# A change to a kernel

A Trainium2 kernel in raw Bass. Each change is traced through the code before it is run; then its result is given, and at the end why.

## The inputs

The reference program's inputs, by name, type and shape:

~~~text
x: float32 [6250, 128]
src: int32 [100000]
dst: int32 [100000]
L0_gnn_W: float32 [128, 128]
L0_gnn_att_src: float32 [8, 16]
L0_gnn_att_dst: float32 [8, 16]
L0_gnn_bias: float32 [128]
L0_gnn_bn_gamma: float32 [128]
L0_gnn_bn_beta: float32 [128]
L1_gnn_W: float32 [128, 128]
L1_gnn_b: float32 [128]
L1_gnn_gamma: float32 [128]
L1_gnn_beta: float32 [128]
L2_gnn_W_pre: float32 [256, 128]
L2_gnn_b_pre: float32 [128]
L2_gnn_W_post: float32 [1664, 128]
L2_gnn_b_post: float32 [128]
L2_gnn_W_lin: float32 [128, 128]
L2_gnn_b_lin: float32 [128]
L2_gnn_gamma: float32 [128]
L2_gnn_beta: float32 [128]
L3_gnn_W_l: float32 [128, 128]
L3_gnn_b_l: float32 [128]
L3_gnn_W_r: float32 [128, 128]
L3_gnn_b_r: float32 [128]
L3_gnn_att: float32 [128]
L3_gnn_bias: float32 [128]
~~~

## The kernel

This version passes the check below. Parts that the changes do not touch are left out, as marked.

~~~python
import concourse.bass as bass
from concourse import mybir
from contextlib import ExitStack
import math
F32, I32, BF16 = mybir.dt.float32, mybir.dt.int32, mybir.dt.bfloat16
ALU, ACT, AX = mybir.AluOpType, mybir.ActivationFunctionType, mybir.AxisListType
P = 128
D = 128
N = 6250
E = 100000
TILES = -(-N // P)
LAST = N - (TILES - 1) * P
# ... lines 13 to 22 left out
HEADS, HF = 8, 16
LN_EPS = BN_EPS = STD_EPS = 1e-5
# ... lines 25 to 31 left out
RING = 16
# ... lines 33 to 48 left out
    sb("ones", [P, P], F32)
    sb("mhalf", [P, P], F32)
# ... lines 51 to 53 left out
    sb("rows", [65, SPAD], I32)
    g["tile_row"], g["slot_row"] = g["rows"][0:1, :], g["rows"][32:33, :]
    g["pick_row"] = g["rows"][64:65, 0:4 * GROUPS]
    sb("rs_out", [P, TILES], F32)
    sb("cnt", [P, TILES], F32)
    sb("X", [P, TILES, D], F32)
# ... lines 60 to 69 left out
    sb("W3", [D, 2 * D + 1], F32)
    sb("b3", [P, 2 * D + 1], F32)
# ... lines 72 to 90 left out
def wait(eng, sem, value):
    if isinstance(value, int) and value <= 0:
        return
    eng.wait_ge(sem, value)
# ... lines 95 to 148 left out
def build_steps(nc, g, x, src, dst, w, H0, XPA, lo_f, hi_f):
    with ExitStack() as ctx:
        def sb(name, shape, dt):
            return ctx.enter_context(nc.sbuf_tensor(name, shape, dt))
        sem = Semaphores(nc, g, "")
        CN = 3
# ... lines 155 to 168 left out
        before = sb("before", [P, IT, SPAD], BF16)
# ... lines 170 to 197 left out
        rstd = sb("rstd", [P, TILES], F32)
        nmr = sb("nmr", [P, TILES], F32)
        HT = sb("HT", [P, 2, CN * P], F32)
# ... lines 201 to 240 left out
        counted = sem("counted")
# ... lines 242 to 245 left out
        turned = sem("turned")
# ... lines 247 to 269 left out
        with nc.Block() as block:
            @block.gpsimd
            def _(pool):
# ... lines 273 to 293 left out
                for i in range(NRT):
                    rows = rstd[:, root_tiles(i)]
# ... lines 296 to 298 left out
                    pool.tensor_tensor(rows, rows, g["mhalf"][:, 0:rows.shape[1]], ALU.pow).then_inc(n_root, 1)
            @block.sync
            def _(sp):
# ... lines 302 to 322 left out
                rows = x[0:whole_tiles, :].rearrange("(t p) d -> p t d", p=P)
# ... lines 324 to 326 left out
                sp.dma_start(g["X"][0:LAST, TILES - 1, :], x[whole_tiles:N, :]).then_inc(x_in[4], 16)
# ... lines 328 to 383 left out
            def _(dve):
# ... lines 385 to 449 left out
                V.tensor_scalar(first_of[:], g["iota_row"][:, 0:HEADS], -float(HF), g["iota_col"][:], ALU.mult, ALU.add).then_inc(ab_done, 1)
# ... lines 451 to 453 left out
                V.scalar_tensor_tensor(own_head[:], first_of[:], float(HF), own_head[:], ALU.is_lt, ALU.mult).then_inc(ab_done, 1)
                dve.wait_ge(ab_done, 3)
                V.tensor_scalar(AB[:, 0:HEADS], own_head[:], att01[:, 0:1], None, ALU.mult)
                V.tensor_scalar(AB[:, HEADS:2 * HEADS], own_head[:], att01[:, 1:2], None, ALU.mult).then_inc(ab_done, 1)
# ... lines 458 to 465 left out
                V.tensor_tensor(locp[:], ef[:, :, P:2 * P], V_tile, ALU.subtract).then_inc(turned, 1)
                dve.wait_ge(turned, 1)
                V.tensor_scalar(v[:], locp[:], 0.0, None, ALU.is_ge).then_inc(turned, 1)
                dve.wait_ge(turned, 2)
                V.scalar_tensor_tensor(v2[:], locp[:], float(P), v[:], ALU.is_lt, ALU.mult).then_inc(turned, 1)
                row_shift(2)
                dve.wait_ge(turned, 3)
# ... lines 473 to 484 left out
                V.tensor_tensor(v[:], key[:], key[:, :, 0:1].to_broadcast([P, IT, P]), ALU.is_equal).then_inc(first_step, 1)
                dve.wait_ge(first_step, 3)
                V.tensor_tensor(v[:], v[:], carried_own[:].unsqueeze(2).to_broadcast([P, IT, P]), ALU.mult).then_inc(first_step, 1)
# ... lines 488 to 508 left out
                for k in range(IT):
                    dve.wait_ge(counted, 2 + k)
# ... lines 511 to 519 left out
            def _(pe):
# ... lines 521 to 529 left out
                ins.then_inc(counted, 1)
# ... lines 531 to 548 left out
                nc.tensor.matmul(ps_t[:, 2, 0:2 * HEADS], WT[:], AB[:], start=True, stop=True).then_inc(w_product, 1)
# ... lines 550 to 558 left out
                for k in range(IT):
# ... lines 560 to 563 left out
                    ins.then_inc(counted, 1)
                pe.wait_ge(v_done, 20 + IT)
        sem.retire()
def per_feature(v, tiles=TILES):
    return v.unsqueeze(1).to_broadcast([P, tiles, v.shape[1]])
class ResidualNorm:
    def __init__(self, nc, g, ctx, name, norm, ch, products, rows_ring, residual=True):
        self.nc, self.g, self.ch, self.residual = nc, g, ch, residual
        self.n = -(-TILES // ch)
        self.R = rows_ring
        def sb(n, shape, dt=F32):
            return ctx.enter_context(nc.sbuf_tensor(name + n, shape, dt))
        self.sem = sem = Semaphores(nc, g, name)
# ... lines 577 to 579 left out
        self.cmv = sb("cmv", [P, 2])
        self.ccol = sb("ccol", [P, 1])
        self.scl = sb("scl", [P, 1])
        self.shf = sb("shf", [P, 1])
        self.rs = sb("rs", [P, TILES, 6])
        self.mv = sb("mv", [P, TILES, 2])
        self.rstd = sb("rstd", [P, TILES])
        self.nmr = sb("nmr", [P, TILES])
        self.H = sb("H", [P, rows_ring, ch, D])
        self.TB = ctx.enter_context(nc.psum_tensor(name + "TB", [P, 2, 512], F32))
        self.TP = None
        if products:
            self.HT = sb("HT", [P, 2, ch, P])
            self.TP = ctx.enter_context(nc.psum_tensor(name + "TP", [P, 2, 512], F32))
        self.ut_turned = sem("ut_turned")
        self.ut_in = sem("ut_in")
        self.col_stats = sem("col_stats")
        self.col_mean = sem("col_mean")
        self.col_var = sem("col_var")
        self.col_root = sem("col_root")
        self.col_step = sem("col_step")
        self.col_ready = sem("col_ready")
        self.applied = sem("applied")
        self.tb_done = sem("tb_done")
        self.x_in = sem("x_in")
        self.row_stats = sem("row_stats")
        self.row_var = sem("row_var")
        self.scaled = sem("scaled")
        self.root = sem("root")
        self.nmr_done = sem("nmr_done")
        self.h_done = sem("h_done")
        self.xh_done = sem("xh_done")
        self.turned = sem("turned")
# ... lines 613 to 618 stand in the diff
        return min((j + 1) * self.ch, TILES) - j * self.ch
    def cols(self, j):
        return slice(j * self.ch * P, min((j + 1) * self.ch, TILES) * P)
    def columns_in(self, act, j, bias):
# ... lines 623 to 625 left out
    def column_stats(self, dve, j):
        lo = j * self.ch * P
        dve.wait_ge(self.ut_in, j + 1)
        self.nc.vector.bn_stats(self.cs[:, j, :], self.UT[:, lo:min(N, lo + self.ch * P)]).then_inc(self.col_stats, 1)
    def column_scale(self, dve):
        V = self.nc.vector
        dve.wait_ge(self.col_stats, self.n)
        V.bn_aggr(self.cmv[:], self.cs[:].rearrange("p k s -> p (k s)")).then_inc(self.col_mean, 1)
        dve.wait_ge(self.col_root, 1)
        V.tensor_tensor(self.scl[:], self.ccol[:], self.gamma, ALU.mult).then_inc(self.col_step, 1)
        dve.wait_ge(self.col_step, 1)
        V.scalar_tensor_tensor(self.shf[:], self.cmv[:, 0:1], -1.0, self.scl[:], ALU.mult, ALU.mult).then_inc(self.col_step, 1)
        dve.wait_ge(self.col_step, 2)
        V.tensor_tensor(self.shf[:], self.shf[:], self.beta, ALU.add).then_inc(self.col_ready, 1)
    def column_root(self, pool):
        pool.wait_ge(self.col_mean, 1)
        pool.tensor_scalar(self.ccol[:], self.cmv[:, 1:2], 1.0, BN_EPS, ALU.mult, ALU.add).then_inc(self.col_var, 1)
        pool.wait_ge(self.col_var, 1)
        pool.tensor_tensor(self.ccol[:], self.ccol[:], self.g["mhalf"][:, 0:1], ALU.pow).then_inc(self.col_root, 1)
    def apply(self, act, j):
        act.wait_ge(self.col_ready, 1)
        cols = self.UT[:, self.cols(j)]
        self.nc.scalar.activation(cols, cols, ACT.Relu, bias=self.shf[:], scale=self.scl[:]).then_inc(self.applied, 1)
    def back(self, pe, j, rows=None):
        pe.wait_ge(self.applied, j + 1)
        wait(pe, self.x_in, j - 1)
        for u in range(self.width(j)):
            t = j * self.ch + u
            out, column = self.TB[:, j % 2, u * P:(u + 1) * P], self.UT[:, t * P:(t + 1) * P]
            if rows is None:
                ins = self.nc.tensor.transpose(out, column, self.g["eye"][:])
            else:
                self.nc.tensor.matmul(out, column, self.g["eye"][:], start=True, stop=False)
                ins = self.nc.tensor.matmul(out, self.g["eye"][:], rows[:, t, :], start=False, stop=True)
        ins.then_inc(self.tb_done, 1)
    def add(self, dve, j):
        X = self.g["X"][:, self.tiles(j), :].rearrange("p t d -> p (t d)")
        dve.wait_ge(self.tb_done, j + 1)
        self.nc.vector.tensor_tensor(X, self.TB[:, j % 2, 0:self.width(j) * P], X, ALU.add).then_inc(self.x_in, 1)
    def statistics(self, dve, j):
        V = self.nc.vector
        t0 = j * self.ch
        dve.wait_ge(self.x_in, j + 1)
        for u in range(self.width(j)):
            ins = V.bn_stats(self.rs[:, t0 + u, :], self.g["X"][:, t0 + u, :])
        ins.then_inc(self.row_stats, 1)
        dve.wait_ge(self.row_stats, j + 1)
        for u in range(self.width(j)):
            ins = V.bn_aggr(self.mv[:, t0 + u, :], self.rs[:, t0 + u, :])
        ins.then_inc(self.row_var, 1)
    def row_root(self, pool, j):
        rstd = self.rstd[:, self.tiles(j)]
        pool.wait_ge(self.row_var, j + 1)
        pool.tensor_scalar(rstd, self.mv[:, self.tiles(j), 1], 1.0, LN_EPS, ALU.mult, ALU.add).then_inc(self.scaled, 1)
        pool.wait_ge(self.scaled, j + 1)
        pool.tensor_tensor(rstd, rstd, self.g["mhalf"][:, 0:self.width(j)], ALU.pow).then_inc(self.root, 1)
    def shift(self, dve, j):
        dve.wait_ge(self.root, j + 1)
        self.nc.vector.scalar_tensor_tensor(self.nmr[:, self.tiles(j)], self.mv[:, self.tiles(j), 0], -1.0, self.rstd[:, self.tiles(j)],
                                            ALU.mult, ALU.mult).then_inc(self.nmr_done, 1)
    def normalise(self, act, j):
# ... lines 687 to 702 stand in the diff
        for u in range(self.width(j)):
            ins = self.nc.tensor.transpose(self.TP[:, j % 2, u * P:(u + 1) * P], self.H[:, j % self.R, u, :], self.g["eye"][:])
# ... lines 705 to 714 stand in the diff
    def then(self, ins):
        ins.then_inc(self.sem, 1)
        self.n = self.n + 1
        self.eng.wait_ge(self.sem, self.n)
# ... lines 719 to 721 left out
def onehot_rows(nodes, loc, k):
    return (nodes[:].unsqueeze(1).to_broadcast([P, GROUP, P]),
            loc[:, bass.ds(k * GROUP, GROUP)].unsqueeze(2).to_broadcast([P, GROUP, P]))
def gat_pass(nc, g, table, XPA, ACC, lo_f, hi_f):
    heads, hd, AC = HEADS, HF, ACC.shape[2]
    own_slope, destination = XPA[:, :, D:D + heads], XPA[:, :, D + heads:D + 2 * heads]
    WC = D + heads
    ROWS = GROUP * heads
    CHANGES = GROUP + 2
    with ExitStack() as ctx:
        def sb(n, shape, dt=F32):
            return ctx.enter_context(nc.sbuf_tensor("e_" + n, shape, dt))
        def ps(n, shape):
            return ctx.enter_context(nc.psum_tensor("e_" + n, shape, F32))
        sem = Semaphores(nc, g, "e_")
# ... lines 737 to 757 left out
        own = sb("own", [ROWS, P])
# ... lines 759 to 761 left out
        R = sb("R", [P, heads])
# ... lines 763 to 775 left out
        PP = ps("PP", [P, 512])
        scores = ET[0:ROWS, 0:P]
        before, beyond = ET[0:ROWS, 192:193], ET[0:ROWS, 200:201]
# ... lines 779 to 784 left out
        weight = PP[:, 0:ROWS].rearrange("p (s h) -> p s h", h=heads)
# ... lines 786 to 826 left out
        counted = sem("counted")
# ... lines 828 to 831 left out
        with nc.Block() as block:
# ... lines 833 to 844 left out
            def _(sp):
                clear_retired(g, sp)
                def body(k, i, b):
# ... lines 848 to 855 left out
                    for t, row in ((MS, "row_start"), (ME, "row_end"), (MF, "row_first")):
                        steps = g[row][bass.ds(k * SLOTS, SLOTS)].rearrange("(s e) -> s e", e=P)
                        sp.dma_start(t[:, c, :], steps.partition_broadcast(heads)).then_inc(masks_in[c], 16)
                in_groups_of_four(sp, body)
            @block.scalar
            def _(act):
                def node_slots(k, i, b):
# ... lines 863 to 865 left out
                    nc.scalar.activation(SQ[:], LR[:, c, :], ACT.Square, bias=g["iota_col"][:], scale=-1.0).then_inc(sq_done, 1)
                    wait_alone(act, sq_done, k + 1, stood)
                    wait_alone(act, dp_done, k - 1, stood)
                    nc.scalar.activation(ST[:, c, :], SQ[:], ACT.Relu, bias=g["ones"][:, 0:1], scale=-1.0).then_inc(st_done, 1)
                def squares(k, b, steps):
                    if steps[0] == 0:
                        nc.scalar.copy(LOC[:, b, :], g["loc"][:, bass.ds(k * GROUP, GROUP)]).then_inc(loc_in, 1)
# ... lines 873 to 894 left out
                nc.scalar.activation(ACC[:].rearrange("p t c -> p (t c)"), g["ones"][:, 0:1].to_broadcast([P, TILES * AC]), ACT.Copy,
                                     scale=0.0).then_inc(acc_done, 1)
# ... lines 897 to 912 left out
            def _(dve):
# ... lines 914 to 998 left out
                def rescale(k, tiles):
                    dve.wait_ge(r_done, k + 1)
                    dve.wait_ge(acc_done, CHANGES * k + 1)
                    for cols in (slice(0, D), slice(D, WC)):
                        rows = ACC[:, bass.ds(tiles[0], 1), cols].rearrange("p o (h f) -> p (o h) f", h=heads)
# ... lines 1004 to 1047 left out
                V.tensor_scalar(g["rs_out"][:], HIST[:, 0:TILES], 1.0, None, ALU.max).then_inc(degrees, 1)
# ... lines 1049 to 1093 left out
                nc.tensor.matmul(OUT[:, 2, 0:GROUPS], g["ones"][0:1, :], g["loc"][0:1, 0:STEPS].rearrange("o (k s) -> o k s", s=GROUP)[:, :, 0],
                                 start=True, stop=True).then_inc(step_nodes, 1)
# ... lines 1096 to 1131 left out
def gatv2_pass(nc, g, table, minus_xr, ACC, att):
    AC = D + 1
    HALF = GROUP // 2
    with ExitStack() as ctx:
        def sb(n, shape, dt=F32):
            return ctx.enter_context(nc.sbuf_tensor("v_" + n, shape, dt))
        sem = Semaphores(nc, g, "v_")
        G = sb("G", [P, 4, GROUP, AC + 1])
        XR = sb("XR", [P, TILES, 3, D], BF16)
# ... lines 1141 to 1152 left out
        R = sb("R", [P, 2, GROUP])
# ... lines 1154 to 1158 left out
        own = sb("own", [GROUP, P])
# ... lines 1160 to 1168 left out
        ROWS = ctx.enter_context(nc.psum_tensor("v_ROWS", [P, 512], F32))
# ... lines 1170 to 1172 left out
        last_row, before = ROWS[0:1, 160:160 + GROUP], ROWS[0:GROUP, 192:193]
# ... lines 1174 to 1438 left out
                    ins = nc.tensor.matmul(OUT[:, h, 0:SPAD // 2], g["ones"][0:1, :], g["loc"][0:1, h * SPAD // 2:(h + 1) * SPAD // 2],
                                           start=True, stop=True)
# ... lines 1441 to 1477 left out
def sum_pass(nc, g, table, ACC, w):
    name = "s_"
    AC = D + 1
    PER = 3
    LAG = -(-(TILES - 1) // GROUP)
    with ExitStack() as ctx:
        sem = Semaphores(nc, g, name)
# ... lines 1485 to 1494 left out
        BATCHES = -(-PNA_PARTS // 4)
# ... lines 1496 to 1510 left out
        with nc.Block() as block:
# ... lines 1512 to 1520 left out
            def _(act):
# ... lines 1522 to 1524 left out
                for q in range(BATCHES):
                    width = len(batch(q))
                    turned = width + (1 if q == BATCHES - 1 else 0)
# ... lines 1528 to 1578 left out
                        ins = nc.tensor.transpose(FUSED[:, len(batch(q)) * P:(len(batch(q)) + 1) * P], g["W3"][:, 0:D], g["eye"][:])
# ... lines 1580 to 1600 left out
def moments_pass(nc, g, table, extremes, ACC):
# ... lines 1602 to 1604 left out
    with ExitStack() as ctx:
        def sb(n, shape, dt=F32):
            return ctx.enter_context(nc.sbuf_tensor(name + n, shape, dt))
        sem = Semaphores(nc, g, name)
# ... lines 1609 to 1652 left out
        with nc.Block() as block:
# ... lines 1654 to 1662 left out
            def _(sp):
                clear_retired(g, sp)
                rows = extremes.rearrange("(s p) c -> p s c", p=P)
# ... lines 1666 to 1684 left out
            def _(act):
                def minus_masks(k, i, b):
                    wait_alone(act, masks_in[b], 16 * (i + 1), stood)
                    wait_alone(act, scanned, 2 * k - 3, stood)
                    nc.scalar.activation(MN[:, b % 2], MS[:, b, :], ACT.Copy, scale=-1.0).then_inc(mn_done, 1)
# ... lines 1690 to 1693 left out
                def back(k, i, b):
                    for q in range(PAIRS):
# ... lines 1696 to 1698 left out
                        nc.scalar.copy(XB[:, b % 2, q], BK[:, q % 2, :].rearrange("p (s c) -> p s c", s=2)).then_inc(xb_done, 1)
                def onehots(k, b):
                    nc.scalar.copy(LOC[:, b % 2, :], g["loc"][:, bass.ds(k * GROUP, GROUP)]).then_inc(loc_in, 1)
# ... lines 1702 to 1708 left out
                    nc.scalar.activation(S[:, b % 2], APART[:], ACT.Relu, bias=g["ones"][:, 0:1], scale=-1.0).then_inc(s_done, 1)
# ... lines 1710 to 1715 left out
                nc.scalar.activation(ACC[:].rearrange("p t c -> p (t c)"), g["ones"][:, 0:1].to_broadcast([P, TILES * 2 * D]), ACT.Copy,
                                     scale=0.0).then_inc(acc_done, 1)
# ... lines 1718 to 1738 left out
                    V.tensor_copy(all_ones[:], g["ones"][:])
# ... lines 1740 to 1750 left out
                    c.then(V.tensor_tensor_scan(out=upto_tile[:], data0=g["ones"][:, 0:TILES], data1=sums_f[:, 1, :], initial=0.0,
                                                op0=ALU.mult, op1=ALU.add))
# ... lines 1753 to 1829 left out
def gat_to_gcn(nc, g, ACC, XPA, H0):
    with ExitStack() as ctx:
        def sb(n, shape):
            return ctx.enter_context(nc.sbuf_tensor("f0_" + n, shape, F32))
        st = ResidualNorm(nc, g, ctx, "r0_", 0, CH, False, 4)
        sem = st.sem
        T = sb("T", [P, TILES, D])
        none = sb("none", [P, TILES])
        es = XPA[:, :, D:D + HEADS]
        mx = sb("mx", [P, TILES, HEADS])
        r = sb("r", [P, TILES, HEADS])
        chain = sem("chain")
        exps = sem("exps")
        rows_scaled = sem("rows_scaled")
# ... lines 1844 to 1865 stand in the diff
            def _(act):
                act.wait_ge(chain, 6)
                nc.scalar.activation(r[:], r[:], ACT.Exp).then_inc(exps, 1)
                nc.scalar.activation(es, es, ACT.Exp).then_inc(exps, 1)
                for j in range(st.n):
                    st.columns_in(act, j, g["b0"][:])
                for j in range(st.n + 2):
                    if j < st.n:
                        st.apply(act, j)
                    if j >= 2:
                        st.normalise(act, j - 2)
            @block.tensor
# ... lines 1878 to 1883 stand in the diff
                        out = st.TB[:, j % 2, u * P:(u + 1) * P]
                        nc.tensor.matmul(out, ACC[:, t, 0:D], g["eye"][:], start=True, stop=False)
                        ins = nc.tensor.matmul(out, XPA[:, t, 0:D], g["eye"][:], start=False, stop=True)
# ... lines 1887 to 1890 left out
            def _(dve):
                V = nc.vector
                c = Count(dve, chain, 0)
                th = [P, TILES, HEADS]
                den, big = ACC[:, :, D:D + HEADS], ACC[:, :, D + HEADS:D + 2 * HEADS]
                c.then(V.tensor_scalar(none[:], ACC[:, :, D], 0.5, -BIG, ALU.is_lt, ALU.mult))
                c.then(V.tensor_tensor(r[:], big, none[:].unsqueeze(2).to_broadcast(th), ALU.add))
                c.then(V.tensor_tensor(es, es, XPA[:, :, D + HEADS:], ALU.max))
                c.then(V.tensor_tensor(mx[:], r[:], es, ALU.max))
                c.then(V.tensor_tensor(r[:], r[:], mx[:], ALU.subtract))
                c.then(V.tensor_tensor(es, es, mx[:], ALU.subtract))
                dve.wait_ge(exps, 2)
                c.then(V.tensor_tensor(mx[:], den, r[:], ALU.mult))
                c.then(V.scalar_tensor_tensor(mx[:], mx[:], SOFTMAX_EPS, es, ALU.add, ALU.add))
# ... lines 1905 to 1918 stand in the diff
                dve.wait_ge(rs_root, 1)
                for j in range(st.n + 3):
                    if j < st.n:
                        st.add(dve, j)
                        st.statistics(dve, j)
# ... lines 1924 to 1934 stand in the diff
        def sb(n, shape, dt=F32):
            return ctx.enter_context(nc.sbuf_tensor("f1_" + n, shape, dt))
        st = ResidualNorm(nc, g, ctx, "r1_", 1, CH, True, 4)
        sem = st.sem
# ... lines 1939 to 1942 left out
        rs_in = sb("rs_in", [P, TILES])
        OP = ctx.enter_context(nc.psum_tensor("f1_OP", [P, 2, 2, 512], F32))
        counted = sem("counted")
        rs_root = sem("rs_root")
        rows_scaled = sem("rows_scaled")
        a_turned = sem("a_turned")
        at_in = sem("at_in")
        b_in = sem("b_in")
        stored = sem("stored")
        with nc.Block() as block:
            @block.gpsimd
            def _(pool):
                pool.wait_ge(counted, 2)
                for j in range(st.n):
                    rs = rs_in[:, st.tiles(j)]
                    pool.tensor_tensor(rs, rs, g["mhalf"][:, 0:st.width(j)], ALU.pow).then_inc(rs_root, 1)
                st.column_root(pool)
                for j in range(st.n + 2):
                    if j < st.n:
                        st.row_root(pool, j)
                    if j >= 2:
                        st.add_rows(pool, j - 2)
            @block.sync
            def _(sp):
                clear_retired(g, sp)
                tab2, own = (g[n].rearrange("(t p) d -> p t d", p=P) for n in ("tab2", "own2"))
                for j in range(st.n):
                    tl = st.tiles(j)
                    sp.wait_ge(st.ht_in, j + 1)
# ... lines 1972 to 1974 left out
                    sp.wait_ge(st.taken, j + 1)
                    sp.dma_start(own[:, tl, :], PD[:, tl, :]).then_inc(stored, 16)
                sp.wait_ge(stored, 16 * 3 * st.n)
            @block.scalar
            def _(act):
                for j in range(st.n + 1):
                    if j < st.n:
                        act.wait_ge(a_turned, j + 1)
                        wait(act, st.ut_turned, j - 1)
                        nc.scalar.copy(AT[:, j % 2, 0:st.width(j) * P], st.TP[:, j % 2, 0:st.width(j) * P]).then_inc(at_in, 1)
                    if j >= 1:
                        st.columns_in(act, j - 1, g["b1"][:])
                for j in range(st.n + 4):
# ... lines 1988 to 1994 left out
                    if i >= 0:
                        act.wait_ge(st.product, i + 1)
                        nc.scalar.copy(B[:, st.tiles(i), :], OP[:, i % 2, 0, 0:st.width(i) * D].rearrange("p (u d) -> p u d", d=D)).then_inc(b_in, 1)
            @block.tensor
            def _(pe):
                for j in range(st.n + 1):
                    if j < st.n:
                        pe.wait_ge(rows_scaled, j + 1)
# ... lines 2003 to 2012 left out
                for j in range(st.n + 3):
# ... lines 2014 to 2018 left out
                    if i >= 0:
                        pe.wait_ge(st.ht_in, i + 1)
                        wait(pe, b_in, i - 1)
                        wait(pe, st.taken, i - 1)
                        for half in range(2):
                            for u in range(st.width(i)):
                                ins = nc.tensor.matmul(OP[:, i % 2, half, u * D:(u + 1) * D], HTF[:, i * CH + u, :],
                                                       g["W2"][:, half * D:(half + 1) * D], start=True, stop=True)
                        ins.then_inc(st.product, 1)
            @block.vector
            def _(dve):
                V = nc.vector
                V.tensor_copy(g["cnt"][:], ACC[:, :, D]).then_inc(counted, 1)
                V.tensor_scalar(rs_in[:], ACC[:, :, D], 1.0, None, ALU.max).then_inc(counted, 1)
                for j in range(st.n + 3):
                    if j < st.n:
                        rows = ACC[:, st.tiles(j), 0:D]
                        dve.wait_ge(rs_root, j + 1)
                        V.tensor_tensor(rows, rows, rs_in[:, st.tiles(j)].unsqueeze(2).to_broadcast([P, st.width(j), D]),
                                        ALU.mult).then_inc(rows_scaled, 1)
                    if j >= 3:
                        st.column_stats(dve, j - 3)
                st.column_scale(dve)
                for j in range(st.n + 4):
# ... lines 2043 to 2048 left out
                    if i >= 0:
                        dve.wait_ge(st.product, i + 1)
                        V.tensor_tensor(PD[:, st.tiles(i), :], OP[:, i % 2, 1, 0:st.width(i) * D].rearrange("p (u d) -> p u d", d=D),
                                        per_feature(g["b_pre"][:], st.width(i)), ALU.add).then_inc(st.taken, 1)
        sem.retire()
def pna_to_gatv2(nc, g, ACC, XR):
    CP = 3
    RING = 5
    PARTS = 13
    URING = 3
    with ExitStack() as ctx:
        def sb(n, shape, dt=F32):
            return ctx.enter_context(nc.sbuf_tensor("f2_" + n, shape, dt))
        st = ResidualNorm(nc, g, ctx, "r2_", 2, CP, True, 3, residual=False)
        sem = st.sem
        mean, sq, T = ACC[:, :, 0:D], ACC[:, :, D:2 * D], ACC[:, :, 0:D + 1]
        OWN = sb("OWN", [P, RING, CP, D])
# ... lines 2066 to 2075 left out
        OP = ctx.enter_context(nc.psum_tensor("f2_OP", [P, 4, 512], F32))
        chain = sem("chain")
# ... lines 2078 to 2082 left out
        scaled = sem("scaled2")
# ... lines 2084 to 2091 left out
        hp_in = sem("hp_in")
        p_product = sem("p_product")
        t0_in = sem("t0_in")
        second = sem("second")
# ... lines 2096 to 2101 stand in the diff
            def _(pool):
                for j in range(st.n):
                    if j >= RING:
                        pool.wait_ge(p_turned, upto[j - RING])
                    for u in range(st.width(j)):
                        t = j * CP + u
# ... lines 2108 to 2115 stand in the diff
                own = g["own2"].rearrange("(t p) d -> p t d", p=P)
                for j in range(st.n):
                    w = st.width(j)
                    if j >= RING:
# ... lines 2120 to 2122 left out
                    sp.dma_start(OWN[:, j % RING, 0:w, :], own[:, st.tiles(j), :]).then_inc(own_in[j % RING], 16)
                    sp.dma_start(HR[:, j % RING, 0:w * P], g["ht2"][:, st.cols(j)]).then_inc(hr_in[j % RING], 16)
                rows = g["tab3"].rearrange("(t p) d -> p t d", p=P)
                for j in range(st.n):
                    sp.wait_ge(st.taken, j + 1)
                    sp.dma_start(rows[:, st.tiles(j), :], T[:, st.tiles(j), :]).then_inc(stored, 16)
                sp.wait_ge(stored, 16 * st.n)
            @block.scalar
            def _(act):
# ... lines 2132 to 2135 left out
                def root(j):
                    act.wait_ge(clipped, j + 1)
                    nc.scalar.activation(sq[:, st.tiles(j), :], sq[:, st.tiles(j), :], ACT.Sqrt).then_inc(rooted, 1)
                def parts_in(t):
                    act.wait_ge(p_turned, t + 1)
                    wait(act, p_product, t - 1)
                    nc.scalar.copy(HP[:, t % 2], st.TP[:, t % 2, :].rearrange("p (a n) -> p a n", a=4)).then_inc(hp_in, 1)
                def first_term(t):
                    act.wait_ge(p_product, t + 1)
                    wait(act, u_done, t - 1)
                    nc.scalar.copy(T0[:, t % 2], OP[:, t % 2, 0:D]).then_inc(t0_in, 1)
# ... lines 2147 to 2150 left out
                act.wait_ge(chain, 1)
                nc.scalar.activation(s2[:], rd[:], ACT.Ln, bias=g["ones"][:, 0:1]).then_inc(logs, 1)
                for j in range(2):
                    square(j)
                    root(j)
                for t in range(TILES):
# ... lines 2157 to 2162 left out
                    if t % CP == 1 and j >= 2:
                        columns_in(j - 2)
                    if t % CP == 2 and j + 2 < st.n:
                        root(j + 2)
# ... lines 2167 to 2179 stand in the diff
                    j, u = t // CP, t % CP
                    if u == 0:
                        pe.wait_ge(rooted, j + 1)
                        pe.wait_ge(lh_added, j + 1)
                        pe.wait_ge(added, j + 1)
                    wait(pe, hp_in, t - 1)
                    for a, part in enumerate((mean[:, t, :], LH[:, j % RING, u, 0, :], LH[:, j % RING, u, 1, :], sq[:, t, :])):
                        ins = nc.tensor.transpose(st.TP[:, t % 2, a * P:(a + 1) * P], part, g["eye"][:])
                    ins.then_inc(p_turned, 1)
                def multiply(t):
# ... lines 2190 to 2194 left out
                    for a in range(4):
                        nc.tensor.matmul(OP[:, t % 2, 0:3 * D].rearrange("p (r d) -> p r d", r=3), HP[:, t % 2, a, :],
# ... lines 2197 to 2212 left out
                for j in range(st.n + 3):
                    if j < st.n:
                        st.back(pe, j)
                    if 0 <= j - 2 < st.n:
                        st.turn(pe, j - 2)
                    i = j - 3
# ... lines 2219 to 2229 stand in the diff
                V = nc.vector
                def by_tile(v, j):
                    return v[:, st.tiles(j)].unsqueeze(2).to_broadcast([P, st.width(j), D])
                def moments(j):
                    tl, w = st.tiles(j), st.width(j)
                    V.tensor_tensor(mean[:, tl, :], mean[:, tl, :], by_tile(rd, j), ALU.mult).then_inc(meaned, 1)
                    V.tensor_tensor(sq[:, tl, :], sq[:, tl, :], by_tile(rd, j), ALU.mult).then_inc(scaled, 1)
                    own = OWN[:, j % RING, 0:w, :]
                    dve.wait_ge(own_in[j % RING], 16 * (j // RING + 1))
                    V.tensor_tensor(own, own, by_tile(has, j), ALU.mult).then_inc(owned, 1)
                def deviations(j):
                    tl, w = st.tiles(j), st.width(j)
                    dve.wait_ge(squared, j + 1)
                    dve.wait_ge(scaled, j + 1)
                    V.tensor_tensor(sq[:, tl, :], sq[:, tl, :], M2[:, j % 2, 0:w, :], ALU.subtract).then_inc(varied, 1)
# ... lines 2245 to 2248 left out
                def ends_of_runs(j):
# ... lines 2250 to 2253 left out
                    V.tensor_tensor(ends, ends, OWN[:, j % RING, 0:w, :].unsqueeze(2).to_broadcast([P, w, 2, D]), ALU.add).then_inc(lh_added, 1)
                def other_terms(t):
                    dve.wait_ge(t0_in, t + 1)
                    V.scalar_tensor_tensor(T0[:, t % 2], OP[:, t % 2, D:2 * D], s1[:, t:t + 1], T0[:, t % 2], ALU.mult, ALU.add).then_inc(second, 1)
# ... lines 2258 to 2287 left out
                for j in range(st.n + 4):
# ... lines 2289 to 2291 left out
                    if 0 <= j - 1 < st.n:
                        st.shift(dve, j - 1)
                    i = j - 4
                    if i >= 0:
# ... lines 2296 to 2304 stand in the diff
        g["loc_end"] = ctx.enter_context(nc.sbuf_tensor("loc_end", [P, SPAD], F32))
        H0 = ctx.enter_context(nc.sbuf_tensor("H0", [P, TILES, D], F32))
        XPA = ctx.enter_context(nc.sbuf_tensor("XPA", [P, TILES, D + 2 * HEADS], F32))
        lo_f = ctx.enter_context(nc.sbuf_tensor("lo_f", [SRC_ROWS, SRC_COLS], BF16))
        hi_f = ctx.enter_context(nc.sbuf_tensor("hi_f", [SRC_ROWS, SRC_COLS], BF16))
        build_steps(nc, g, w["x"], w["src"], w["dst"], w, H0, XPA, lo_f, hi_f)
        ACC = ctx.enter_context(nc.sbuf_tensor("ACC0", [P, TILES, D + 2 * HEADS], F32))
        gat_pass(nc, g, g["tab0"], XPA, ACC, lo_f, hi_f)
        gat_to_gcn(nc, g, ACC, XPA, H0)
def layer_gcn(nc, g, w):
    with ExitStack() as ctx:
        ACC = ctx.enter_context(nc.sbuf_tensor("ACC1", [P, TILES, D + 1], F32))
        sum_pass(nc, g, g["tab1"], ACC, w)
        gcn_to_pna(nc, g, ACC)
def layer_pna(nc, g, XR):
    with ExitStack() as ctx:
        ACC = ctx.enter_context(nc.sbuf_tensor("ACC2", [P, TILES, 2 * D], F32))
        moments_pass(nc, g, g["tab2"], g["ends2"], ACC)
        pna_to_gatv2(nc, g, ACC, XR)
def layer_gatv2(nc, g, XR, out):
    with ExitStack() as ctx:
        sem = Semaphores(nc, g, "z_")
        ACC = ctx.enter_context(nc.sbuf_tensor("ACC3", [P, TILES, D + 1], F32))
# ... lines 2328 to 2332 left out
        scaled = sem("scaled")
# ... lines 2334 to 2338 left out
        with nc.Block() as block:
            @block.vector
            def _(dve):
# ... lines 2342 to 2346 left out
                for j in range(HERE):
# ... lines 2348 to 2352 left out
                    V.scalar_tensor_tensor(g["X"][:, tl, :], ACC[:, tl, 1:D + 1], 0.0, g["X"][:, tl, :], ALU.max, ALU.add).then_inc(out_rows, 1)
            @block.scalar
            def _(act):
                def rectify(j):
                    tl = slice(j * CH, min((j + 1) * CH, TILES))
                    act.wait_ge(biased, j - HERE + 1)
                    nc.scalar.activation(ACC[:, tl, 1:D + 1], ACC[:, tl, 1:D + 1], ACT.Relu).then_inc(rectified, 1)
                act.wait_ge(denominators, 2)
                for j in range(HERE, NCH):
                    for t in range(j * CH, min((j + 1) * CH, TILES)):
                        ins = nc.scalar.activation(ACC[:, t, 1:D + 1], ACC[:, t, 1:D + 1], ACT.Copy, scale=rd[:, t:t + 1])
                    ins.then_inc(scaled, 1)
# ... lines 2365 to 2368 left out
            def _(pool):
                def add(j):
                    tl = slice(j * CH, min((j + 1) * CH, TILES))
                    pool.wait_ge(rectified, j - HERE + 1)
                    pool.tensor_tensor(g["X"][:, tl, :], g["X"][:, tl, :], ACC[:, tl, 1:D + 1], ALU.add).then_inc(other_rows, 1)
                for j in range(HERE, NCH):
                    tl = slice(j * CH, min((j + 1) * CH, TILES))
                    pool.wait_ge(scaled, j - HERE + 1)
                    pool.tensor_tensor(ACC[:, tl, 1:D + 1], ACC[:, tl, 1:D + 1], per_feature(g["bias3"][:], tl.stop - tl.start), ALU.add).then_inc(biased, 1)
# ... lines 2378 to 2381 left out
            def _(sp):
                whole = (TILES - 1) * P
                rows = out[0:whole, :].rearrange("(t p) d -> p t d", p=P)
                def store(j):
                    sp.dma_start(rows[:, j * CH:(j + 1) * CH, :], g["X"][:, j * CH:(j + 1) * CH, :]).then_inc(stored, 16)
# ... lines 2387 to 2393 left out
                sp.dma_start(out[whole:N, :], g["X"][0:LAST, TILES - 1, :]).then_inc(stored, 16)
                sp.wait_ge(stored, 16 * NCH)
def gnn_kernel(nc, w, out):
    with ExitStack() as ctx:
# ... lines 2398 to 2400 left out
        with nc.sbuf_tensor("XR3n", [P, TILES, D], F32) as XR:
# ... lines 2402 to 2421 left out
~~~

## The check

Each version is built for the chip and then run in the instruction-level simulator with its race detector on. The run must end, and the outputs must be finite and agree with the reference within bounds. A version can fail by a data race, a semaphore race, a deadlock, NaN or inf, wrong values, a read of memory that it has not written, or a refusal by the build. The simulator fills memory that was never written with NaN and refuses most reads of bytes that still belong to an earlier tile.

## Change 1, to the kernel above

~~~diff
--- before.py
+++ after.py
@@ -613,6 +613,8 @@
         self.ht_in = sem("ht_in")
         self.product = sem("product")
         self.taken = sem("taken")
+        self.pool_taken = sem("pool_taken")
+        self.on_pool = [j for j in range(self.n) if j % 5 in (1, 3)]
     def tiles(self, j):
         return slice(j * self.ch, min((j + 1) * self.ch, TILES))
     def width(self, j):
@@ -687,16 +689,30 @@
         act.wait_ge(self.nmr_done, j + 1)
         if self.residual:
             wait(act, self.xh_done, j - self.R + 1)
-        wait(act, self.turned if self.TP is not None else self.taken, j - self.R + 1)
+        if self.TP is not None:
+            wait(act, self.turned, j - self.R + 1)
+        elif j >= self.R:
+            act.wait_ge(*self.row_taken(j - self.R))
         for u in range(self.width(j)):
             t = j * self.ch + u
             ins = self.nc.scalar.activation(self.H[:, j % self.R, u, :], self.g["X"][:, t, :], ACT.Relu,
                                             bias=self.nmr[:, t:t + 1], scale=self.rstd[:, t:t + 1])
         ins.then_inc(self.h_done, 1)
+    def normalise_rows(self, pool, j):
+        pool.wait_ge(self.nmr_done, j + 1)
+        wait(pool, self.turned, j - self.R + 1)
+        for u in range(self.width(j)):
+            t = j * self.ch + u
+            ins = pool.tensor_scalar(self.H[:, j % self.R, u, :], self.g["X"][:, t, :], self.rstd[:, t:t + 1], self.nmr[:, t:t + 1],
+                                     ALU.mult, ALU.add)
+        ins.then_inc(self.h_done, 1)
     def add_rows(self, pool, j):
         X = self.g["X"][:, self.tiles(j), :]
         pool.wait_ge(self.h_done, j + 1)
         pool.tensor_tensor(X, X, self.H[:, j % self.R, 0:self.width(j), :], ALU.add).then_inc(self.xh_done, 1)
+    def row_taken(self, j):
+        here = [i for i in range(j + 1) if (i in self.on_pool) == (j in self.on_pool)]
+        return (self.pool_taken if j in self.on_pool else self.taken), len(here)
     def turn(self, pe, j):
         pe.wait_ge(self.h_done, j + 1)
         wait(pe, self.ht_in, j - 1)
@@ -705,10 +721,11 @@
         ins.then_inc(self.turned, 1)
     def turned_in(self, act, j, out=None):
         act.wait_ge(self.turned, j + 1)
+        func = ACT.Copy
         if out is None:
             wait(act, self.product, j - 1)
-            out = self.HT[:, j % 2, 0:self.width(j), :]
-        self.nc.scalar.copy(out, self.TP[:, j % 2, 0:self.width(j) * P].rearrange("p (u n) -> p u n", n=P)).then_inc(self.ht_in, 1)
+            out, func = self.HT[:, j % 2, 0:self.width(j), :], ACT.Relu
+        self.nc.scalar.activation(out, self.TP[:, j % 2, 0:self.width(j) * P].rearrange("p (u n) -> p u n", n=P), func).then_inc(self.ht_in, 1)
 class Count:
     def __init__(self, eng, sem, before):
         self.eng, self.sem, self.n = eng, sem, before
@@ -1844,22 +1861,36 @@
         own_scaled = sem("own_scaled")
         rs_root = sem("rs_root")
         stored = sem("stored")
+        CHAIN = 11
+        def by_head(eng, rows, weight, j, done):
+            heads = rows[:, st.tiles(j), 0:D].rearrange("p t (h f) -> p t h f", h=HEADS)
+            eng.tensor_tensor(heads, heads, weight[:, st.tiles(j), :].unsqueeze(3).to_broadcast([P, st.width(j), HEADS, HF]),
+                              ALU.mult).then_inc(done, 1)
+        def scale_rows(eng, j, done):
+            eng.tensor_tensor(T[:, st.tiles(j), :], st.H[:, j % st.R, 0:st.width(j), :],
+                              g["rs_out"][:, st.tiles(j)].unsqueeze(2).to_broadcast([P, st.width(j), D]), ALU.mult).then_inc(done, 1)
         with nc.Block() as block:
             @block.gpsimd
             def _(pool):
                 pool.tensor_tensor(g["rs_out"][:], g["rs_out"][:], g["mhalf"][:, 0:TILES], ALU.pow).then_inc(rs_root, 1)
+                pool.wait_ge(chain, CHAIN)
+                for j in range(st.n):
+                    by_head(pool, XPA, es, j, own_scaled)
                 st.column_root(pool)
+                pool.wait_ge(rs_root, 1)
                 for j in range(st.n + 2):
                     if j < st.n:
                         st.row_root(pool, j)
                     if j >= 2:
                         st.add_rows(pool, j - 2)
+                        if j - 2 in st.on_pool:
+                            scale_rows(pool, j - 2, st.pool_taken)
             @block.sync
             def _(sp):
                 clear_retired(g, sp)
                 rows = g["tab1"].rearrange("(t p) d -> p t d", p=P)
                 for j in range(st.n):
-                    sp.wait_ge(st.taken, j + 1)
+                    sp.wait_ge(*st.row_taken(j))
                     sp.dma_start(rows[:, st.tiles(j), :], T[:, st.tiles(j), :]).then_inc(stored, 16)
                 sp.wait_ge(stored, 16 * st.n)
             @block.scalar
@@ -1878,6 +1909,7 @@
             def _(pe):
                 for j in range(st.n):
                     wait(pe, st.ut_in, j - 1)
+                    pe.wait_ge(rows_scaled, j + 1)
                     pe.wait_ge(own_scaled, j + 1)
                     for u in range(st.width(j)):
                         t = j * CH + u
@@ -1905,14 +1937,9 @@
                 c.then(V.reciprocal(mx[:], mx[:]))
                 c.then(V.tensor_tensor(r[:], r[:], mx[:], ALU.mult))
                 c.then(V.tensor_tensor(es, es, mx[:], ALU.mult))
-                def by_head(rows, weight, j, done):
-                    heads = rows[:, st.tiles(j), 0:D].rearrange("p t (h f) -> p t h f", h=HEADS)
-                    V.tensor_tensor(heads, heads, weight[:, st.tiles(j), :].unsqueeze(3).to_broadcast([P, st.width(j), HEADS, HF]),
-                                    ALU.mult).then_inc(done, 1)
                 for j in range(st.n + 2):
                     if j < st.n:
-                        by_head(ACC, r, j, rows_scaled)
-                        by_head(XPA, es, j, own_scaled)
+                        by_head(V, ACC, r, j, rows_scaled)
                     if j >= 2:
                         st.column_stats(dve, j - 2)
                 st.column_scale(dve)
@@ -1924,11 +1951,9 @@
                     if 0 <= j - 1 < st.n:
                         st.shift(dve, j - 1)
                     i = j - 3
-                    if i >= 0:
+                    if i >= 0 and i not in st.on_pool:
                         dve.wait_ge(st.h_done, i + 1)
-                        V.tensor_tensor(T[:, st.tiles(i), :], st.H[:, i % st.R, 0:st.width(i), :],
-                                        g["rs_out"][:, st.tiles(i)].unsqueeze(2).to_broadcast([P, st.width(i), D]),
-                                        ALU.mult).then_inc(st.taken, 1)
+                        scale_rows(V, i, st.taken)
         sem.retire()
 def gcn_to_pna(nc, g, ACC):
     with ExitStack() as ctx:
@@ -2096,6 +2121,7 @@
         u_done = sem("u_done")
         u_turned = sem("u_turned")
         stored = sem("stored")
+        xr_in = sem("xr_in")
         upto = [min((j + 1) * CP, TILES) for j in range(st.n)]
         with nc.Block() as block:
             @block.gpsimd
@@ -2108,8 +2134,11 @@
                         pool.indirect_dma_start(out=LH[:, j % RING, u].rearrange("p m d -> p (m d)"), out_offset=None, in_=g["ends2"][:, :],
                                                 in_offset=bass.IndirectOffsetOnAxis(ap=g["end_idx"][:, t:t + 1], axis=0)).then_inc(lh_in[j % RING], 16)
                 st.column_root(pool)
-                for j in range(st.n):
-                    st.row_root(pool, j)
+                for j in range(st.n + 1):
+                    if j < st.n:
+                        st.row_root(pool, j)
+                    if j >= 1:
+                        st.normalise_rows(pool, j - 1)
             @block.sync
             def _(sp):
                 clear_retired(g, sp)
@@ -2167,13 +2196,16 @@
                 first_term(TILES - 1)
                 for j in range((TILES - 2) // CP - 1, st.n):
                     columns_in(j)
-                for j in range(st.n + 3):
+                for j in range(st.n + 4):
                     if j < st.n:
                         st.apply(act, j)
-                    if 0 <= j - 2 < st.n:
-                        st.normalise(act, j - 2)
-                    if j >= 3:
+                    if 0 <= j - 3 < st.n:
                         st.turned_in(act, j - 3)
+                    i = j - 4
+                    if i >= 0:
+                        act.wait_ge(st.product, i + 1)
+                        nc.scalar.activation(XR[:, st.tiles(i), :], OP[:, 2 * (i % 2) + 1, 0:st.width(i) * D].rearrange("p (u d) -> p u d", d=D),
+                                             ACT.Copy, scale=-1.0).then_inc(xr_in, 1)
             @block.tensor
             def _(pe):
                 def turn(t):
@@ -2219,11 +2251,13 @@
                     if i >= 0:
                         pe.wait_ge(st.ht_in, i + 1)
                         wait(pe, st.taken, i - 1)
+                        wait(pe, xr_in, i - 1)
                         for u in range(st.width(i)):
                             nc.tensor.matmul(OP[:, 2 * (i % 2), u * (D + 1):(u + 1) * (D + 1)], st.HT[:, i % 2, u, :],
                                              g["W3"][:, 0:D + 1], start=True, stop=True)
-                            ins = nc.tensor.matmul(OP[:, 2 * (i % 2) + 1, u * D:(u + 1) * D], st.HT[:, i % 2, u, :],
-                                                   g["W3"][:, D + 1:2 * D + 1], start=True, stop=True)
+                            own = OP[:, 2 * (i % 2) + 1, u * D:(u + 1) * D]
+                            nc.tensor.matmul(own, g["ones"][0:1, :], g["b3"][0:1, D + 1:2 * D + 1], start=True, stop=False)
+                            ins = nc.tensor.matmul(own, st.HT[:, i % 2, u, :], g["W3"][:, D + 1:2 * D + 1], start=False, stop=True)
                         ins.then_inc(st.product, 1)
             @block.vector
             def _(dve):
@@ -2296,9 +2330,7 @@
                         w = st.width(i)
                         dve.wait_ge(st.product, i + 1)
                         V.tensor_tensor(T[:, st.tiles(i), :], OP[:, 2 * (i % 2), 0:w * (D + 1)].rearrange("p (u d) -> p u d", d=D + 1),
-                                        per_feature(g["b3"][:, 0:D + 1], w), ALU.add)
-                        V.scalar_tensor_tensor(XR[:, st.tiles(i), :], OP[:, 2 * (i % 2) + 1, 0:w * D].rearrange("p (u d) -> p u d", d=D), -1.0,
-                                               per_feature(g["b3"][:, D + 1:2 * D + 1], w), ALU.mult, ALU.subtract).then_inc(st.taken, 1)
+                                        per_feature(g["b3"][:, 0:D + 1], w), ALU.add).then_inc(st.taken, 1)
         sem.retire()
 def layer_gat(nc, g, w):
     with ExitStack() as ctx:
~~~

### Trace

1. The diff, hunk by hunk.
 - ResidualNorm gains semaphore `pool_taken` and list `on_pool` (j % 5 in 1, 3).
 - `normalise` waits on `turned` if TP exists, else on `row_taken(j - R)`. New `normalise_rows` on Pool writes H from X, rstd and nmr without a ReLU. New `row_taken` is added.
 - `turned_in` becomes an activation: Copy when `out` is given, Relu into HT otherwise.
 - `gat_to_gcn`: `by_head` takes an engine; Pool scales XPA after `chain` 11; `scale_rows` writes T from H and rs_out, on Pool for `on_pool` chunks and on DVE for the rest. The SP waits by chunk class, and PE also waits `rows_scaled`.
 - `pna_to_gatv2`: semaphore `xr_in`; Pool normalises; ACT writes XR from OP banks 1 and 3; PE adds the b3 bias with a K=1 matmul; DVE writes only T.

2. Does Pool's `wait_ge(chain, CHAIN)` with 11 ever pass, and not too early? `Count(dve, chain, 0)` counts none 1, r 2, es 3, mx 4, r 5, es 6, then after `exps` mx 7, the scalar_tensor_tensor 8, reciprocal 9, r 10, es 11. The eleventh is `V.tensor_tensor(es, es, mx[:], ALU.mult)`, exactly what Pool reads. The count cannot pass 11, and the value is met on completion of that write.

3. Pool's `by_head(pool, XPA, es, j, own_scaled)` writes columns 0:D of XPA and reads es, columns D:D+8. The operand is [P, w, 8, 16] in SBUF, with no PSUM, so Pool may take it. After chain 11 DVE touches only ACC, r and statistics. PE reads both `ACC[:, t, 0:D]` and `XPA[:, t, 0:D]`. One wait covered both while DVE did the two in order; now the two engines are independent. The added `pe.wait_ge(rows_scaled, j + 1)` beside `own_scaled` covers ACC. Both are needed and both are there.

4. Can the early Pool loop close a cycle? It waits on nothing after chain 11, so all chunks get scaled. PE chunk j waits `ut_in` j-1, ACT follows PE, DVE column_stats follows ACT, and `column_root` waits `col_mean` only after Pool's loop. No arrow returns to that loop.

5. `row_taken` counts. CH is on a line left out; its chunk count is n. j=0: here=[0], taken 1. j=1: pool_taken 1. j=2: [0,2], taken 2. j=3: pool_taken 2. j=4: taken 3. j=6: [1,3,6], pool_taken 3. j=5: [0,2,4,5], taken 4. DVE increments `taken` in order of non-listed chunks and Pool increments `pool_taken` in order of listed ones, one engine per semaphore. The SP's wait before storing T chunk j therefore names that chunk's own write.

6. H slot reuse in layer 0, R=4. ACT chunk 5 overwrites slot 1, read for chunk 1 by `add_rows` and by Pool's `scale_rows`. The waits are xh_done ≥ 2 and pool_taken ≥ 1: both readers closed. Chunk 6 overwrites slot 2: xh_done ≥ 3 and taken ≥ 2, which is DVE's chunk 2. Chunk 4: xh_done ≥ 1, taken ≥ 1. Every reader is named.

7. Is H ready for Pool's `scale_rows`? `add_rows` has just waited `h_done` j+1 on the same queue. rs_out was written in place by Pool's first instruction. The Trainium skill warns that successive Pool instructions are no barrier between Q7 cores; `pool.wait_ge(rs_root, 1)` stands before the loop, and DVE keeps its own. Closed.

8. Layer 0 cycle test around a middle chunk m=7. ACT trip 9 needs pool_taken for chunk 3, count 2, issued at Pool trip 5; that needs row_var 6 from DVE trip 5, which needs tb_done 6 and applied 6, from ACT trip 5. For m=8 it needs taken for chunk 4, at DVE trip 7, needing ACT trip 7 while ACT stands in trip 10. Always earlier trips. The tail trips n, n+1 and n+2 issue the last add, scale and DVE chunk.

9. Layer 1. TP exists, so `normalise` keeps its old waits. There `turned_in` feeds HTF; with `out` given func stays Copy, the same values. H on ACT keeps its Relu. If the call in the omitted lines gave no `out`, Relu on already rectified data would not change it either.

10. Layer 2 values. Pool computes X·rstd + nmr, PE transposes it, ACT applies Relu on the way into HT. Transposing and rectifying commute, and `residual=False` with no `add_rows` leaves `turn` as the printed reader of H. The product sees the same operand.

11. Ordering of `normalise_rows`: it waits nmr_done j+1; DVE's `shift` issues that after waiting root j+1, and after `statistics` waited x_in j+1. So X, mv, rstd (Pool's own) and nmr are complete. The [P,1] scalars are F32 on the same partitions. n=17 with CP=3, last width 1. H slot: chunk 3 waits turned ≥ 1, so chunk 0 has left slot 0; chunk 16 waits 14, covering chunk 13 in slot 1. Only the last of three instructions increments h_done: could it signal before the first is written? Each Q7 core takes the next instruction only after its share of the previous one, and completion requires all eight cores with writes drained, so the last completion covers the earlier ones.

12. Layer 2 cycle test. Pool trip j does row_root(j), then normalise_rows(j-1), which needs DVE trip j's shift(j-1). That shift waits root j, given by Pool trip j-1. Trip 0 does no normalise. PE trip 5: back(5) needs ACT apply(5); turn(3) needs h_done 4 (Pool trip 4) and ht_in 2 (ACT trip 4); product(2) needs ht_in 3 from ACT trip 5, taken ≥ 1, xr_in ≥ 1. ACT trip 5 does apply(5), turned_in(2) needing turned 3 from PE trip 4, then XR(1) needing product 2 from PE trip 4. XR(0) came at ACT trip 4. Nothing waits on its own future. Tails: ACT runs to j=20, XR(16); PE to j=19, product(16).

13. OP banks. Chunk i uses banks 0 and 1 or 2 and 3. DVE reads the even bank, ACT the odd one, never a shared bank. PE's chunk 2 rewrites 0 and 1 after taken ≥ 1 and xr_in ≥ 1; chunk 3 waits 2 and 2. With the added `wait(pe, xr_in, i - 1)` both readers are covered. HT slot reuse is held by `wait(act, self.product, j - 1)`.

14. Does the second `start=True` in the odd bank destroy u=0's sum? `own` for u=0 gets bias with start=True then the product with start=False; only then does u=1 start. The Trainium skill says first_mm clears the bank's bits, not its data, and u=0 is finished. The accumulate for each u directly follows its own setting of the bits in that bank. The increment sits on the last matmul, and matmuls complete in program order.

15. The bias operand: ones[0:1, :] is K=1, M=128; b3[0:1, 129:257] is K=1, N=128, both at partition 0, F32. The result is b on every row. ACT's scale=-1.0 gives -(hW+b), matching the removed (OP·-1) - b. The lines loading b3 are left out; the removed DVE line read the same columns on every partition in this pass, so row 0 carries the bias. Whether its load is ordered for PE rests on those lines. A wait for its completion in an earlier block would cover it.

16. XR width is st.width(i) tiles per chunk, 49 in all, 16·3+1, written before `gatv2` runs. No new SBUF or PSUM is allocated. Four semaphore declarations are new; the total is in omitted lines and growth is small.

17. Weighing: no fault was found. The riskiest new access is PE rewriting OP's odd bank while ACT drains it, closed by `wait(pe, xr_in, i - 1)`; next is H slot reuse in layer 0, closed by `act.wait_ge(*self.row_taken(j - self.R))`. The forecast is a pass, with residual doubt over the omitted load of b3 and the semaphore total.

Verdict before the run: it passes the check (chance of passing: 88 in 100).

### Result

The version passed the check. It also gave the right result on a Trainium2 chip.

## Why change 1 passed

A near version deadlocked:

~~~text
DeadlockException: Deadlock detected!
simulate(): machine quiescent with 73 timeline(s) still parked — deadlock:
  core 0 I-7524: parked on SemWait { wait: SyncWait { sync_type: semaphore, id: 211, ant_name: Some("r0_chain"), wait_mode: sem_ge_imm, wait_value: Some(12), wait_reg: None }, receive_overhead_ns: 35 }
  core 0 I-7624: parked on SemWait { wait: SyncWait { sync_type: semaphore, id: 210, ant_name: Some("r0_taken"), wait_mode: sem_ge_imm, wait_value: Some(1), wait_reg: None }, receive_overhead_ns: 0 }
[cut]
~~~

From that version to this one (the hunks that bear on the fault; 13 others are left out):

~~~diff
--- before.py
+++ after.py
@@ -1845,21 +1862,28 @@
         rs_root = sem("rs_root")
         stored = sem("stored")
-        CHAIN = 12
+        CHAIN = 11
         def by_head(eng, rows, weight, j, done):
             heads = rows[:, st.tiles(j), 0:D].rearrange("p t (h f) -> p t h f", h=HEADS)
             eng.tensor_tensor(heads, heads, weight[:, st.tiles(j), :].unsqueeze(3).to_broadcast([P, st.width(j), HEADS, HF]),
                               ALU.mult).then_inc(done, 1)
+        def scale_rows(eng, j, done):
+            eng.tensor_tensor(T[:, st.tiles(j), :], st.H[:, j % st.R, 0:st.width(j), :],
+                              g["rs_out"][:, st.tiles(j)].unsqueeze(2).to_broadcast([P, st.width(j), D]), ALU.mult).then_inc(done, 1)
         with nc.Block() as block:
             @block.gpsimd
             def _(pool):
+                pool.tensor_tensor(g["rs_out"][:], g["rs_out"][:], g["mhalf"][:, 0:TILES], ALU.pow).then_inc(rs_root, 1)
                 pool.wait_ge(chain, CHAIN)
                 for j in range(st.n):
                     by_head(pool, XPA, es, j, own_scaled)
+                st.column_root(pool)
                 pool.wait_ge(rs_root, 1)
-                for j in range(st.n):
-                    st.add_rows(pool, j)
-                    pool.tensor_tensor(T[:, st.tiles(j), :], st.H[:, j % st.R, 0:st.width(j), :],
-                                       g["rs_out"][:, st.tiles(j)].unsqueeze(2).to_broadcast([P, st.width(j), D]),
-                                       ALU.mult).then_inc(st.taken, 1)
+                for j in range(st.n + 2):
+                    if j < st.n:
+                        st.row_root(pool, j)
+                    if j >= 2:
+                        st.add_rows(pool, j - 2)
+                        if j - 2 in st.on_pool:
+                            scale_rows(pool, j - 2, st.pool_taken)
             @block.sync
             def _(sp):
~~~

The easiest place to break is the fixed count that Pool waits for before scaling XPA. Change 1 moves `by_head(pool, XPA, es, j, own_scaled)` off the DVE queue. Its guard is `pool.wait_ge(chain, CHAIN)` with `CHAIN = 11`.

In `gat_to_gcn` DVE makes exactly eleven `c.then` calls: six before `dve.wait_ge(exps, 2)`, then the product, the `scalar_tensor_tensor`, the reciprocal, the r product and the es product. The eleventh writes `es`, which Pool reads, so the wait is reachable and not early. This rule follows from the code: a wait for more increments than are ever issued never passes.

The near version had `CHAIN = 12`, and the hunks shown do not touch the eleven calls. The message shows I-7524 parked on `r0_chain` with `wait_value: Some(12)`, which is that Pool wait. The other printed wait, I-7624 on `r0_taken` for 1, is likely SP's `sp.wait_ge(st.taken, j + 1)` at j=0. Pool made every `st.taken` increment there, after the stuck wait. The other parked timelines are cut. No chip run of the near version is given; the Trainium skill lists unsatisfiable semaphore waits as a cause of hangs.

With the work on two engines, PE needs both `rows_scaled` and `own_scaled`, and it has both. In `gat_to_gcn`, `row_taken` makes each H reuse and each store of T wait for the engine that handled that chunk. `xr_in` guards the OP banks that ACT drains.

The trace in hindsight. The forecast was right. Step 2 decided it: it counted the chain to 11 and tied the last increment to the write of `es`. Steps 3, 6 and 13 closed the other main risks.

Step 3 is false in "After chain 11 DVE touches only ACC, r and statistics": DVE later also handles X, TB, H, T, `rs_out`, `scl`, `shf` and `nmr`. None of these is XPA's columns, so its finding stands. Step 16 is false in "Four semaphore declarations are new": there are two, `pool_taken` and `xr_in`, which make four semaphores because three `ResidualNorm` objects are built.

Steps 9, 15 and 16 rested partly on left-out lines. The pass settles, for the checker, the `b3` load and the semaphore total; the chip run gave the right result too.

To carry over. When work moves to another engine behind a wait on a hard-coded chain count, count the increments actually issued and confirm that the last one is the write the new reader needs. Then check that every consumer waits for each engine whose share of the work it needs.
